# A change to a kernel

A Trainium2 kernel in raw Bass. Each change is traced through the code before it is run; then its result is given, and at the end why.

## The inputs

From the reference program:

~~~python
kernel_name = 'mk_adaln_attn_ffn_d4_seqx_r8_a2a9c1'
~~~

The reference program's inputs, by name, type and shape:

~~~text
x: float32 [4, 256, 256]
fside_BxSxS_0: float32 [4, 256, 256]
cond_512: float32 [4, 64]
L0_cond_w: float32 [256]
L0_cond_u: float32 [256]
L0_attn_w_qkv: float32 [256, 768]
L0_attn_b_qkv: float32 [768]
L0_attn_w_out: float32 [256, 256]
L0_attn_b_out: float32 [256]
L0_cond2_w: float32 [256]
L0_cond2_u: float32 [256]
L0_ffn_gate_w: float32 [16, 256]
L0_ffn_w13: float32 [16, 352, 256]
L0_ffn_w2: float32 [16, 256, 176]
L0_ffn_sw13: float32 [704, 256]
L0_ffn_sw2: float32 [256, 352]
L1_cond_w: float32 [256]
L1_cond_u: float32 [256]
L1_attn_key: float32 [2, 256, 256]
L1_attn_value: float32 [2, 256, 256]
L1_attn_Wqkv: float32 [768, 256]
L1_attn_Wproj: float32 [256, 256]
L1_attn_bproj: float32 [256]
L1_cond2_w: float32 [256]
L1_cond2_u: float32 [256]
L1_ffn_router_w: float32 [8, 256]
L1_ffn_gate_w: float32 [8, 176, 256]
L1_ffn_up_w: float32 [8, 176, 256]
L1_ffn_down_w: float32 [8, 256, 176]
L2_cond_w: float32 [256]
L2_cond_u: float32 [256]
L2_attn_A: float32 [256, 64]
L2_attn_B: float32 [256, 64]
L2_attn_C_w: float32 [256, 256]
L2_attn_C_b: float32 [256]
L2_attn_D_w: float32 [256, 256]
L2_attn_D_b: float32 [256]
L2_attn_log_delta: float32 [256]
L2_cond2_w: float32 [256]
L2_cond2_u: float32 [256]
L2_ffn_w_gate: float32 [1024, 256]
L2_ffn_w_up: float32 [1024, 256]
L2_ffn_w_down: float32 [256, 1024]
L2_ffn_ln_weight: float32 [1024]
L3_cond_w: float32 [256]
L3_cond_u: float32 [256]
L3_attn_Wq: float32 [256, 512]
L3_attn_Wk: float32 [256, 256]
L3_attn_Wv: float32 [256, 256]
L3_attn_Wo: float32 [512, 256]
L3_cond2_w: float32 [256]
L3_cond2_u: float32 [256]
L3_ffn_Wg: float32 [8, 256, 256]
L3_ffn_Wu: float32 [8, 256, 256]
L3_ffn_Wd: float32 [8, 256, 256]
L3_ffn_Ga: float32 [2, 256, 64]
L3_ffn_Gb: float32 [2, 64, 256]
L3_ffn_Ua: float32 [2, 256, 64]
L3_ffn_Ub: float32 [2, 64, 256]
L3_ffn_Da: float32 [2, 256, 64]
L3_ffn_Db: float32 [2, 64, 256]
L3_ffn_Wr: float32 [256, 8]
L3_ffn_temperature: float32 [1]
~~~

## The kernel

This version passes the check below. Parts that the changes do not touch are left out, as marked.

~~~python
from contextlib import ExitStack
import numpy as np
import concourse.bass as bass
from concourse import mybir
F32 = mybir.dt.float32
F32R = mybir.dt.float32r
BF16 = mybir.dt.bfloat16
ALU = mybir.AluOpType
ACT = mybir.ActivationFunctionType
AX = mybir.AxisListType
P = 128
B, T, C = 4, 256, 256
N = B * T
KC = C // P
HALF = N // 2
# ... lines 16 to 27 left out
G_SLOT = (0, 3, 1, 0, 2, 3, 1, 2)
UNITS = ([(0, 0)] + [u for b in range(B) for u in ((0, b + 1), (1, b)) if u != (0, B)]
# ... lines 30 to 34 left out
def build(nc, io, out):
    ctx = ExitStack()
    with ctx:
# ... lines 38 to 48 left out
        G = sb("G", [P, 4, KC, N])
# ... lines 50 to 86 left out
        w_gu_hi = sb("w_gu_hi", [P, 2, 512], F32R)
# ... lines 88 to 132 left out
        wkv_exp = sem("wkv_exp")
# ... lines 134 to 147 left out
        def decay_act(act, o):
            n, b = UNITS[o]
# ... lines 150 to 158 left out
        def scan_dve(dve, back, ch, o):
            n, b = UNITS[o]
            if o and not back:
                dve.wait_ge(g_done, o)
                dve.wait_ge(wkv_row, o if o < A3.made else o + 1)
# ... lines 164 to 180 left out
        def den_dve(dve, o, e=None):
            n, b = UNITS[o]
            tok = slice(b * T, b * T + T)
            e = wkv_e[:, :, :] if e is None else e[:, :, tok]
            dve.wait_ge(wkv_exp, o + 1)
# ... lines 186 to 190 left out
        def by_ln(o):
            n = UNITS[o][0]
# ... lines 193 to 204 left out
        def quotient_dve(dve, o):
            n, b = UNITS[o]
# ... lines 207 to 214 left out
            dve.scalar_tensor_tensor(out=G[:, G_SLOT[n], :, b * T:b * T + T], in0=wkv_num[:, :, :],
# ... lines 216 to 218 left out
            den = wkv_y[:, ch, 1, :]
            dve.wait_ge(wkv_den, o + 1)
            dve.reciprocal(den, den).then_inc(wkv_inv, 1)
        def gate_out_dve(dve, o):
            n, b = UNITS[o]
            dve.wait_ge(wkv_inv, inv_at(o) + 2)
            dve.wait_ge(wkv_summed, o + 1)
            dve.scalar_tensor_tensor(out=G[:, G_SLOT[n], :, b * T:b * T + T], in0=wkv_y[:, :, 1, :], scalar=1e8,
                                     in1=wkv_num[:, :, :], op0=ALU.min, op1=ALU.mult).then_inc(g_done, 1)
        def scale_act(act, ch, o):
            n, b = UNITS[o]
            act.wait_ge(wkv_fwd, 2 * o + ch + 1)
            y = wkv_y[:, ch, :, 0:T - 1]
# ... lines 232 to 237 stand in the diff
                if o:
                    act.wait_ge(g_done, o)
            else:
                act.wait_ge(wkv_ev, o)
            if o:
                act.wait_ge(setup_a, (6, 7, 9, 10)[b])
                for ch in range(KC):
                    last = side_exp_act(act, wkv_e[:, ch, :], ch, n, b)
            else:
                for ch in range(KC):
                    last = act.activation(wkv_e[:, ch, :], side[:, ch, b * T:b * T + T], ACT.Exp, bias=wu[:, 1, ch, n:n + 1])
            last.then_inc(wkv_exp, 1)
        def sum_pool(pool, o):
# ... lines 251 to 265 left out
        lora_sb = G[0:64, 0, :, 0:768]
        wq_raw = G[:, 2, :, :].rearrange("p a b -> p (a b)")
# ... lines 268 to 374 left out
        def setup_act(act):
# ... lines 376 to 391 left out
            act.preload_act_table_set("natural_log_exp_and_others")
# ... lines 393 to 480 left out
        n_gated = sem("n_gated")
        n_proj = sem("n_proj")
# ... lines 483 to 485 left out
        n_vproj = sem("n_vproj")
# ... lines 487 to 502 left out
        class SoftmaxAttention:
# ... lines 504 to 506 left out
            def __init__(self, name, gate, units, x_ready, x_value, first, causal):
                self.name, self.gate, self.units = name, gate, units
                self.x_ready, self.x_value = x_ready, x_value
                self.first, self.causal = first, causal
# ... lines 511 to 519 left out
            def proj_pe(self, pe, b, n):
                f = self.first + b
                if n == 0:
                    pe.wait_ge(n_gated, f + 1)
# ... lines 524 to 527 left out
                if n == 2 and b == 0 and not self.causal:
                    pe.wait_ge(F0.x_done, 4)
# ... lines 530 to 536 left out
                mm.then_inc(n_proj, 1)
            def values_pe(self, pe, b):
                pe.wait_ge(n_added, 4 * (self.first + b) + 1)
# ... lines 540 to 543 left out
                mm.then_inc(n_vproj, 1)
            def heads(self, p):
                return ((i, (2 * p + i) // 4, slice(SLOT * ((2 * p + i) % 4), SLOT * ((2 * p + i) % 4) + SLOT)) for i in range(2))
            def scores_pe(self, pe, b, p):
                f = self.first + b
# ... lines 549 to 560 left out
            def turn_pe(self, pe, b, g):
                f = self.first + b
# ... lines 563 to 579 left out
            def scores_t_pe(self, pe, b, g):
                i = 4 * (self.first + b) + g
# ... lines 582 to 590 left out
            def mix_pe(self, pe, b, g):
                f = self.first + b
# ... lines 593 to 607 left out
            def sums_pe(self, pe, b):
                f = self.first + b
# ... lines 610 to 616 left out
            def spread_pe(self, pe, b, half):
                f = self.first + b
# ... lines 619 to 635 left out
            def tanh_act(self, act):
                if not self.causal:
# ... lines 638 to 641 left out
                    act.preload_act_table_set("natural_log_exp_and_others")
            def inputs(self, b):
                return hb if self.causal else G[:, G_SLOT[self.gate], :, b * T:b * T + T]
            def heads_act(self, act, b, n):
                if self.causal:
                    return
                f, pair = self.first + b, self.PAIRS[n]
                act.wait_ge(n_proj, 4 * f + n + 1)
# ... lines 650 to 659 left out
            def exp_act(self, act, b, g):
                i = 4 * (self.first + b) + g
# ... lines 662 to 665 left out
            def ctx_act(self, act, b, half):
                f = self.first + b
# ... lines 668 to 672 left out
            def scale_act(self, act, b, i, ch):
                if i < len(self.units[b]):
                    scale_act(act, ch, self.units[b][i])
            def units_exp_act(self, act, b, i):
                if i < len(self.units[b]):
                    exp_act(act, self.units[b][i])
            def inv_act(self, act, b, i):
                if i < len(self.units[b]):
                    decay_act(act, self.units[b][i] + 1)
                    inv_act(act, self.units[b][i])
            def scan_dve(self, dve, b, i, back, ch):
                if i < len(self.units[b]):
                    scan_dve(dve, back, ch, self.units[b][i])
            def den_dve(self, dve, b, i):
                if i < len(self.units[b]):
                    den_dve(dve, self.units[b][i])
            def made_dve(self, dve, b, i):
                if i < len(self.units[b]):
                    quotient_dve(dve, self.units[b][i])
            def gate_dve(self, dve, b):
                g = G[:, G_SLOT[self.gate], :, b * T:b * T + T]
                dve.wait_ge(n_tanh, self.first // 2 + b // 2 + 1)
                dve.wait_ge(g_done, UNITS.index((self.gate, b)) + 1)
                if self.causal and b:
                    dve.wait_ge(n_vproj, b)
                dve.scalar_tensor_tensor(out=hb[:, :, :] if self.causal else g, in0=self.tanh[:, :, b * T:b * T + T], scalar=1.0,
                                         in1=g, op0=ALU.add, op1=ALU.mult).then_inc(n_gated, 1)
            def values_dve(self, dve, b):
                f = self.first + b
                dve.wait_ge(n_vproj, f + 1)
# ... lines 703 to 713 left out
            def rope_dve(self, dve, b, n):
# ... lines 715 to 717 left out
                dve.wait_ge(n_proj, 4 * b + n + 1)
# ... lines 719 to 761 left out
            def max_dve(self, dve, b, p):
                f, g = self.first + b, p // 2
# ... lines 764 to 775 left out
            def add_dve(self, dve, b, g):
                dve.wait_ge(n_turned, 4 * (self.first + b) + g + 1)
                q = qk[:, g, :]
                dve.tensor_tensor(q, bank[7][:, 0:T], q, ALU.add).then_inc(n_added, 1)
            def inv_dve(self, dve, b):
                dve.wait_ge(n_sums, self.first + b + 1)
                dve.reciprocal(self.inv, bank[7][:, 0:T]).then_inc(n_inv, 1)
            def norm_dve(self, dve, b, half):
                dve.wait_ge(n_spread, 2 * (self.first + b) + half + 1)
                m = self.mixed(b)[:, 2 * half:2 * half + 2, :]
                dve.tensor_tensor(m, self.spread_bank(b, half).rearrange("p (g t) -> p g t", g=2), m, ALU.mult).then_inc(n_normed, 1)
            def tail_dve(self, dve, b):
                dve.wait_ge(n_out, self.first + b + 1)
# ... lines 789 to 819 left out
            def sum_pool(self, pool, b, i):
                if i < len(self.units[b]):
                    sum_pool(pool, self.units[b][i])
        class CausalAttention(SoftmaxAttention):
            def pe(self, pe):
# ... lines 825 to 871 left out
                F0.gate_pe(pe, 0, 0)
                self.spread_pe(pe, B - 1, 0)
                F0.up_pe(pe, 0, 0)
                self.spread_pe(pe, B - 1, 1)
                F0.logits_pe(pe, 0)
                self.out_pe(pe, B - 1)
            def act(self, act):
                act.wait_ge(misc_in, 16 * 3)
                self.tanh_act(act)
                for b in range(B):
                    self.units_exp_act(act, b, 0)
                    if b:
                        self.exp_act(act, b - 1, 3)
                    self.scale_act(act, b, 0, 0)
                    self.scale_act(act, b, 0, 1)
# ... lines 887 to 900 stand in the diff
                F0.tanh_act(act, 0)
                self.ctx_act(act, B - 1, 1)
            def dve(self, dve):
                dve.wait_ge(misc_in, 16 * 3)
                dve.wait_ge(n_zeroed, 1)
                self.gate_dve(dve, 0)
                keys_dve(dve)
                self.tables_dve(dve)
                dve.wait_ge(n_tab, 11)
                self.rope_dve(dve, 0, 0)
                self.rope_dve(dve, 0, 1)
                for b in range(B):
                    self.max_dve(dve, b, 0)
# ... lines 914 to 942 left out
                    if b:
                        self.tail_dve(dve, b - 1)
                    self.scan_dve(dve, b, 1, True, 0)
                    self.add_dve(dve, b, 3)
                    self.scan_dve(dve, b, 1, True, 1)
                    self.den_dve(dve, b, 1)
                    if b + 1 < B:
                        self.rope_dve(dve, b + 1, 0)
                        self.rope_dve(dve, b + 1, 1)
                    self.made_dve(dve, b, 1)
                F0.gate_h_dve(dve, 0)
                F0.low_h_dve(dve, 0)
# ... lines 955 to 960 stand in the diff
                pe.wait_ge(attn_w[self.name], 32)
                pe.wait_ge(n_zeroed, 2)
                self.proj_pe(pe, 0, 0)
                self.proj_pe(pe, 0, 1)
                for b in range(B):
                    if b:
                        self.scores_t_pe(pe, b - 1, 3)
                        self.mix_pe(pe, b - 1, 2)
                    self.proj_pe(pe, b, 2)
                    self.scores_pe(pe, b, 0)
                    self.proj_pe(pe, b, 3)
                    self.scores_pe(pe, b, 1)
# ... lines 973 to 1013 left out
            def out_pe(self, pe, tb, sources):
                if sources[0] == 0 and tb == 0:
                    pe.wait_ge(n_maxed, 8 * (self.first + B))
                if sources[-1] == B - 1:
                    pe.wait_ge(n_normed, 2 * (self.first + B) - 1 + tb // 2)
                else:
                    pe.wait_ge(n_normed, 2 * (self.first + B) - 2)
# ... lines 1021 to 1026 left out
            def act(self, act):
# ... lines 1028 to 1030 left out
                for b in range(B):
# ... lines 1032 to 1040 left out
                    if b == 0:
                        act.wait_ge(n_gated, self.first + B)
# ... lines 1043 to 1045 left out
                    self.exp_act(act, b, 2)
                    self.scale_act(act, b, 1, 0)
                    self.ctx_act(act, b, 0)
                    self.scale_act(act, b, 1, 1)
                    self.units_exp_act(act, b, 1)
                    if b + 1 < B:
                        self.heads_act(act, b + 1, 0)
                        self.heads_act(act, b + 1, 1)
                    if b + 1 == B:
                        self.exp_act(act, b, 3)
                    self.inv_act(act, b, 1)
                    if b == B - 2:
                        for p in (0, 1):
# ... lines 1059 to 1064 stand in the diff
                for b in range(B):
                    self.max_dve(dve, b, 0)
                    self.scan_dve(dve, b, 0, False, 0)
                    if b == 0:
                        self.gate_dve(dve, 1)
                    self.max_dve(dve, b, 1)
                    self.scan_dve(dve, b, 0, False, 1)
                    self.max_dve(dve, b, 2)
                    self.scan_dve(dve, b, 0, True, 0)
                    self.add_dve(dve, b, 0)
                    self.max_dve(dve, b, 3)
                    self.scan_dve(dve, b, 0, True, 1)
                    if b == 0:
# ... lines 1078 to 1129 left out
        class CappedAttention:
            PAIRS = (0, 2, 1, 3)
            WIDE = 384
            def __init__(self, gate, made, x_ready, x_value):
                self.gate, self.made = gate, made
# ... lines 1135 to 1279 left out
            def act(self, act):
                self.gate_act(act, 0)
                act.wait_ge(mixer_step, 10)
                decay_act(act, self.made)
                exp_act(act, self.made)
                for n in range(3):
                    self.heads_act(act, 0, n)
                for b in range(B):
# ... lines 1288 to 1292 left out
                    scale_act(act, 0, self.made + b)
                    self.exp_act(act, b, 1)
                    scale_act(act, 1, self.made + b)
# ... lines 1296 to 1306 left out
                    if b + 1 < B:
                        decay_act(act, self.made + b + 1)
                        exp_act(act, self.made + b + 1)
                F3.tanh_act(act, 0)
                self.ctx_act(act, B - 1, 3)
            def gate_dve(self, dve, b):
                dve.wait_ge(c_tanh, b + 1)
                if b == 0:
                    dve.wait_ge(g_done, UNITS.index((self.gate, B - 1)) + 1)
                dve.scalar_tensor_tensor(out=hb[:, :, :], in0=hb[:, :, :], scalar=1.0,
                                         in1=G[:, G_SLOT[self.gate], :, b * T:b * T + T], op0=ALU.add, op1=ALU.mult)\
# ... lines 1318 to 1351 left out
            def dve(self, dve):
# ... lines 1353 to 1356 left out
                for b in range(B):
                    if b + 1 < B:
                        self.gate_dve(dve, b + 1)
                    o = self.made + b
# ... lines 1361 to 1384 left out
            def pool(self, pool):
                for b in range(B):
                    for g in range(GROUPS):
# ... lines 1388 to 1394 left out
                        if g == 2:
                            sum_pool(pool, self.made + b)
# ... lines 1397 to 1408 left out
            sem("ffn_gu_hi"),
# ... lines 1410 to 1413 left out
            sem("ffn_up_mm"),
# ... lines 1415 to 1424 left out
        class Experts:
            PERIOD = 10
            def __init__(self, name, gate, order, plain, experts, rows, units, unit_from, x_ready, x_value, route_at, sources, before, k):
                self.before = before
                self.name, self.gate, self.order, self.plain, self.E, self.rows = name, gate, order, plain, experts, rows
                self.chunks = len(order)
                self.units, self.unit_from, self.x_ready, self.x_value, self.route_at = units, unit_from, x_ready, x_value, route_at
                self.sources = sources
                s = lambda n: sem(f"{name}_ffn_{n}")
                self.tanh, self.gated, self.hi, self.lo, self.logits, self.c_turned, self.c_copied, self.c_out, self.x_done = ffn_sems
                self.r_step, self.r_act = s("r_step"), s("r_act")
                self.w_in, self.c_in = [s("w_in0"), s("w_in1")], [s("c_in0"), s("c_in1")]
                (self.gu_hi, self.gu_lo, self.d_hi, self.d_lo, self.gate_mm, self.up_mm, self.down, self.silu, self.act_hi,
                 self.mul, self.act_lo, self.weighted) = chunk_sems
                self.k = k
                self.loaded = 2 if name == "L3" else plain
                self.c0 = before.c0 + before.chunks if before is not None else 0
                self.w0 = before.w0 + before.chunks - before.plain if before is not None else 0
                self.turn_banks = (0, 1) if plain else (5, 6)
                self.logit_bank = bank[7 if name == "L3" else 4]
                first = c_rows[:, 0, :].rearrange("p (k t) -> p k t", k=KC) if name == "L3" else h[:, :, 0:HALF]
# ... lines 1446 to 1451 stand in the diff
                r0 = self.order[p] * P
                return [(max(e * self.rows, r0) - r0, min((e + 1) * self.rows, r0 + P) - r0, e)
                        for e in range(self.E) if e * self.rows < r0 + P and (e + 1) * self.rows > r0]
            def c_loads(self, p):
                return 16 * sum(len(self.pieces(q)) for q in range(self.loaded, p + 1) if q % 2 == p % 2)
            def load_w(self, sp, p):
                if p >= 2:
                    sp.wait_ge(self.d_lo, self.c0 + p - 1)
                    sp.wait_ge(self.gu_lo, self.c0 + p - 1)
                sp.dma_start(w_raw[:, p % 2, :], self.sources(self.order[p])).then_inc(self.w_in[p % 2], 16)
            def load_c(self, sp, p):
                if p >= self.plain + 2:
# ... lines 1464 to 1473 left out
            def sp(self, sp):
# ... lines 1475 to 1482 left out
                for p in range(self.loaded, self.plain + 2):
                    self.load_c(sp, p)
                for p in range(3, self.chunks + 1):
                    if p > self.plain + 2:
# ... lines 1487 to 1491 left out
                            if p == TERNARY[i] + 3:
                                wq_sum_sp(sp, i)
                            if p == TERNARY[i] + 4:
                                wq_back_sp(sp, i)
                            if p == TERNARY[i] + 8 and i < 2:
                                wq_load_sp(sp, i + 1)
            def three(self, pe, o, w_hi, w_lo, r_hi, r_lo, start, stop):
                pe.matmul(o, w_hi, r_hi, start=start, stop=False)
                pe.matmul(o, w_lo, r_hi, start=False, stop=False)
                return pe.matmul(o, w_hi, r_lo, start=False, stop=stop)
            def gate_pe(self, pe, p, half):
                L = self
# ... lines 1504 to 1517 stand in the diff
            def rows_pe(self, pe, p, half, n):
                tok = slice(half * HALF, half * HALF + HALF)
                for kc in range(KC):
                    w = slice((2 * n + kc) * P, (2 * n + kc) * P + P)
                    mm = self.three(pe, bank[2 * half + n][:, :], w_gu_hi[:, p % 2, w], w_gu_lo[:, p % 2, w],
                                    h_hi[:, kc, tok], h_lo[:, kc, tok], kc == 0, kc == KC - 1)
                return mm
            def gate_up_pe(self, pe, p, half):
                self.gate_pe(pe, p, half)
                self.up_pe(pe, p, half)
            def down_pe(self, pe, p, half):
                L, slot = self, p % 2
                if half == 0:
                    pe.wait_ge(L.d_lo, L.c0 + p + 1)
                if p == 0 and half == 0:
                    pe.wait_ge(L.r_step, 1 if L.name != "L3" else 2)
                    if not L.plain:
                        pe.wait_ge(L.c_copied, 2 * L.k + 2)
                pe.wait_ge(L.act_lo, L.count(p, half))
# ... lines 1537 to 1553 left out
            def turn_pe(self, pe):
                L, E = self, self.E
                if L.plain:
                    pe.wait_ge(L.act_lo, L.count(1, 0))
# ... lines 1558 to 1561 left out
                                          route[:, 0, (half * 4 + tt) * E:(half * 4 + tt + 1) * E], ident[:, :])
                    mm.then_inc(L.c_turned, 1)
            def first_weights_pe(self, pe):
                pe.wait_ge(self.c_copied, 2 * self.k + 2)
                for half in range(2):
                    pe.matmul(bank[FIRST_BANKS[half]][:, :], one_row[0:1, :], c_t[0:1, half * HALF:half * HALF + HALF],
                              start=True, stop=True).then_inc(first_mm, 1)
            def first_weights_act(self, act, half):
                act.wait_ge(first_mm, half + 1)
                act.activation(c_rows[:, 1, half * HALF:half * HALF + HALF], bank[FIRST_BANKS[half]][:, :], ACT.Copy)\
                   .then_inc(first_copied, 1)
            def pe(self, pe):
                L = self
# ... lines 1575 to 1587 stand in the diff
                    L.turn_pe(pe)
                    L.down_pe(pe, 1, 0)
                    pe.wait_ge(L.c_copied, 2 * L.k + 2)
                    L.gate_up_pe(pe, 2, 0)
                    L.gate_up_pe(pe, 2, 1)
                    L.down_pe(pe, 1, 1)
                else:
                    if L.name == "L1":
                        L.turn_pe(pe)
                    L.gate_up_pe(pe, 1, 0)
                    L.gate_up_pe(pe, 1, 1)
                    if L.name == "L3":
                        L.turn_pe(pe)
# ... lines 1601 to 1603 left out
                    L.gate_pe(pe, 2, 1)
                    L.down_pe(pe, 0, 0)
                    if L.name == "L3":
                        pe.wait_ge(first_copied, 2)
                    L.down_pe(pe, 0, 1)
                for p in range(3 if L.plain else 2, L.chunks):
                    for half in range(2):
                        if p > 2:
                            L.gate_pe(pe, p, half)
                        L.up_pe(pe, p, half)
                        L.down_pe(pe, p - 1, half)
                for half in range(2):
                    L.down_pe(pe, L.chunks - 1, half)
# ... lines 1617 to 1636 stand in the diff
                    act.wait_ge(self.down, self.count(p - 1, half))
                act.activation(act_hi[:, half, :], self.product(p, half), ACT.Copy).then_inc(self.act_hi, 1)
            def extra_act(self, act, p, half):
                unit, i, _ = self.at(p, half)
                if unit is not None and i == 4:
                    scale_act(act, 0, unit)
                    scale_act(act, 1, unit)
                if unit is not None and i == 8 and unit + 1 < A3.made:
                    decay_act(act, unit + 1)
                if self.name == "L0":
                    for t in range(3):
                        if p == TERNARY[t]:
                            ternary_abs_act(act, t, half)
                        if p == TERNARY[t] + 5:
                            ternary_act(act, t, half)
# ... lines 1652 to 1657 stand in the diff
                else:
                    act.wait_ge(L.x_ready, L.x_value)
                act.activation(L.h[half], x[:, :, half * HALF:half * HALF + HALF], ACT.Tanh, scale=0.5).then_inc(L.tanh, 1)
            def split_h_act(self, act, half):
                act.wait_ge(self.gated, 2 * self.k + half + 1)
                act.activation(h_hi[:, :, half * HALF:half * HALF + HALF], self.h[half], ACT.Copy).then_inc(self.hi, 1)
            def act(self, act):
                L, n = self, self.chunks
                L.split_h_act(act, 0)
                if L.name != "L1":
# ... lines 1668 to 1687 stand in the diff
                        L.copies_act(act)
                    L.silu_act(act, 1, 0)
                    L.split_gu_act(act, 2)
                    L.silu_act(act, 1, 1)
                    if L.name == "L3":
                        L.copies_act(act)
                    L.hi_act(act, 0, 0)
                    if L.name == "L3":
                        L.first_weights_act(act, 0)
                    L.hi_act(act, 0, 1)
                    if L.name == "L3":
                        L.first_weights_act(act, 1)
# ... lines 1700 to 1711 stand in the diff
                    L.split_d_act(act, p)
                    if p + 1 < n:
                        L.split_gu_act(act, p + 1)
                    L.hi_act(act, p - 1, 1)
                    L.extra_act(act, p, 0)
                    L.silu_act(act, p, 1)
                    L.hi_act(act, p, 0)
                    L.extra_act(act, p, 1)
                L.hi_act(act, n - 1, 1)
            def copies_act(self, act):
                L = self
                for half in range(2):
                    act.wait_ge(L.c_turned, 2 * L.k + half + 1)
                    act.activation(c_t[0:L.E, half * HALF:half * HALF + HALF], bank[L.turn_banks[half]][0:L.E, :], ACT.Copy)\
                       .then_inc(L.c_copied, 1)
            def at(self, p, half):
                k, i = divmod(4 * (p - self.unit_from) + 2 * half, self.PERIOD)
                unit = self.units[k] if 0 <= k < len(self.units) else None
                return unit, i, self.units[k - 1] if 0 < k <= len(self.units) else None
# ... lines 1731 to 1738 left out
            def sum_pool(self, pool, p, half):
                unit, i, _ = self.at(p, half)
                if unit is not None and i == 8:
                    sum_pool(pool, unit)
# ... lines 1743 to 1755 left out
            def gates_dve(self, dve, p, half, k):
                unit, i, before = self.at(p, half)
# ... lines 1758 to 1760 left out
                if unit is not None:
                    if point in (1, 2):
                        scan_dve(dve, False, point - 1, unit)
                    if point in (5, 6):
                        scan_dve(dve, True, point - 5, unit)
                    if point == 7:
                        den_dve(dve, unit, G[:, G_SLOT[UNITS[unit][0]], :, :])
                    if point in (8, 9):
                        inv_dve(dve, point - 8, unit)
# ... lines 1770 to 1777 left out
            def product(self, p, half):
                return bank[2 * half + 1][:, :] if p or self.plain else act_m[:, half, :]
            def weigh_dve(self, dve, p, half):
                L, m = self, self.product(p, half)
                if p < L.plain:
                    return
                weights = c_rows[:, p % 2, half * HALF:half * HALF + HALF]
                if p >= L.loaded:
                    if half == 0:
                        dve.wait_ge(L.c_in[p % 2], L.c_loads(p))
                elif p == 0:
                    dve.wait_ge(first_mm, half + 1)
                    weights = bank[FIRST_BANKS[half]][:, :]
# ... lines 1791 to 1807 stand in the diff
                dve.wait_ge(L.act_hi, L.count(p, half))
                dve.tensor_tensor(act_lo[:, half, :], L.product(p, half), act_hi[:, half, :].bitcast(F32), ALU.subtract)\
                   .then_inc(L.act_lo, 1)
            def gate_h_dve(self, dve, half):
                L = self
                dve.wait_ge(L.tanh, 2 * L.k + half + 1)
                dve.wait_ge(g_done, UNITS.index((L.gate, 2 * half + 1)) + 1)
                dve.scalar_tensor_tensor(out=L.h[half], in0=L.h[half], scalar=1.0,
                                         in1=G[:, G_SLOT[L.gate], :, half * HALF:half * HALF + HALF],
                                         op0=ALU.add, op1=ALU.mult).then_inc(L.gated, 1)
            def low_h_dve(self, dve, half):
                L, tok = self, slice(half * HALF, half * HALF + HALF)
                dve.wait_ge(L.gated, 2 * L.k + half + 1)
                dve.wait_ge(L.hi, 2 * L.k + half + 1)
                dve.tensor_tensor(h_lo[:, :, tok], L.h[half], h_hi[:, :, tok].bitcast(F32), ALU.subtract).then_inc(L.lo, 1)
            def dve(self, dve):
# ... lines 1824 to 1840 stand in the diff
                            L.gates_dve(dve, 0, half, k)
                    for half in range(2):
                        L.weigh_dve(dve, 0, half)
                    for half in range(2):
                        L.lo_dve(dve, 0, half)
                        L.weigh_dve(dve, 1, half)
                        L.mul_dve(dve, 1, half)
                        L.gates_dve(dve, 1, half, 0)
                    L.lo_dve(dve, 1, 0)
                    for half in range(2):
                        L.gates_dve(dve, 1, half, 1)
                assert L.steps == L.route_steps, L.steps
                for p in range(2, L.chunks):
                    for half in range(2):
                        L.weigh_dve(dve, p, half)
                        L.lo_dve(dve, p - 1 + half, 1 - half)
                        L.mul_dve(dve, p, half)
                        L.gates_dve(dve, p, half, 0)
                        L.gates_dve(dve, p, half, 1)
                L.lo_dve(dve, L.chunks - 1, 1)
                for half in range(2):
                    dve.wait_ge(L.down, L.count(L.chunks - 1, half))
# ... lines 1863 to 1936 left out
            def route1_dve(self, dve):
                L, do, tb = self, lambda ins: self.done(dve, ins), self.tab
                if L.name == "L0":
                    dve.wait_ge(L.r_act, 1)
                    do(dve.tensor_tensor(tb(4), tb(3), tb(2), ALU.mult))
                    do(dve.tensor_reduce(route_s[:, 2, :], tb(3), AX.X, ALU.add))
                    do(dve.tensor_reduce(route_s[:, 3, :], tb(4), AX.X, ALU.add))
                    do(dve.scalar_tensor_tensor(out=route_s[:, 4, :], in0=route_s[:, 2, :], scalar=1e-20, in1=route_s[:, 3, :],
                                                op0=ALU.mult, op1=ALU.add))
                    do(dve.reciprocal(route_s[:, 5, :], route_s[:, 4, :]))
                    do(dve.tensor_tensor(tb(0), tb(4), L.per(5), ALU.mult))
                elif L.name == "L3":
                    do(dve.tensor_tensor(tb(2), tb(5), L.kth(1), ALU.is_gt))
                    do(dve.tensor_tensor(tb(3), tb(5), L.kth(1), ALU.is_equal))
                    L.count_dve(dve, 6, 3)
                    do(dve.tensor_tensor(route_s[:, 3, :], L.top[:, :, 0], L.top[:, :, 1], ALU.is_gt))
                    do(dve.tensor_scalar(route_s[:, 3, :], route_s[:, 3, :], -1.0, 2.5, ALU.mult, ALU.add))
                    do(dve.tensor_tensor(tb(6), tb(6), L.per(3), ALU.is_lt))
                    do(dve.tensor_tensor(tb(6), tb(6), tb(3), ALU.mult))
                    do(dve.tensor_tensor(tb(2), tb(2), tb(6), ALU.add))
                    do(dve.tensor_tensor(tb(5), tb(5), tb(2), ALU.mult))
                    do(dve.tensor_reduce(route_s[:, 4, :], tb(5), AX.X, ALU.add))
                    do(dve.tensor_scalar(route_s[:, 4, :], route_s[:, 4, :], 1e-8, None, ALU.max))
# ... lines 1960 to 1967 left out
                    do(dve.tensor_reduce(route_s[:, 0, :], tb(4), AX.X, ALU.add))
                    do(dve.tensor_scalar(route_s[:, 0, :], route_s[:, 0, :], 1e-8, None, ALU.max))
                    do(dve.reciprocal(route_s[:, 3, :], route_s[:, 0, :]))
                    do(dve.tensor_tensor(tb(0), tb(4), L.per(3), ALU.mult))
            def route_act(self, act):
                L, tb = self, self.tab
                if L.name == "L0":
                    act.wait_ge(L.r_step, 10)
                    act.activation(tb(3), tb(3), ACT.Exp).then_inc(L.r_act, 1)
                elif L.name == "L1":
                    act.wait_ge(L.r_step, 10)
                    act.activation(route_s[:, 0, :], route_s[:, 0, :], ACT.Tanh, scale=0.5).then_inc(L.r_act, 1)
# ... lines 1980 to 1985 stand in the diff
            @property
            def route_steps(self):
                return dict(L0=24, L1=15, L3=39)[self.name]
        cd_w = sem("cd_w")
        mixer_tanh = sem("mixer_tanh")
        mixer_gated = sem("mixer_gated")
        mixer_mm = sem("mixer_mm")
        mixer_sig = sem("mixer_sig")
        mixer_step = sem("mixer_step")
        mixer_x = sem("mixer_x")
        C_B, D_B, LOG_DELTA, DECAY, AB = (slice(KC * i, KC * i + KC) for i in range(5))
        def mixer_pe(pe):
            pe.wait_ge(cd_w, 16)
            for half in range(2):
                tok = slice(half * HALF, half * HALF + HALF)
                pe.wait_ge(mixer_gated, half + 1)
                for m in range(KC):
                    for col, first in ((C, 4), (0, 0)):
                        if half == 0 and m and first == 0:
                            pe.wait_ge(lora_add, 10)
                        for kc in range(KC):
                            mm = pe.matmul(bank[first + 2 * m + half][:, :], w_attn[:, kc, col + m * P:col + m * P + P],
                                           h[:, kc, tok], start=(kc == 0), stop=(kc == KC - 1))
                        mm.then_inc(mixer_mm, 1)
        def mixer_act(act):
# ... lines 2011 to 2017 left out
            act.wait_ge(wkv_bwd, 2 * A3.made)
# ... lines 2019 to 2026 left out
        def mixer_gate_dve(dve, half):
            tok = slice(half * HALF, half * HALF + HALF)
            dve.wait_ge(mixer_tanh, half + 1)
            dve.scalar_tensor_tensor(out=h[:, :, tok], in0=h[:, :, tok], scalar=1.0, in1=G[:, G_SLOT[4], :, tok],
                                     op0=ALU.add, op1=ALU.mult).then_inc(mixer_gated, 1)
        def mixer_dve(dve):
# ... lines 2033 to 2036 left out
            for half in range(2):
# ... lines 2038 to 2046 left out
                dve.wait_ge(wkv_row, A3.made)
# ... lines 2048 to 2088 left out
        def bit_gate_dve(dve, half):
            tok = slice(half * HALF, half * HALF + HALF)
            dve.wait_ge(bit_tanh, half + 1)
            dve.scalar_tensor_tensor(out=h[:, :, tok], in0=h[:, :, tok], scalar=1.0, in1=G[:, G_SLOT[5], :, tok],
# ... lines 2093 to 2156 left out
        def bit_act(act):
# ... lines 2158 to 2165 left out
            def silu(t):
# ... lines 2167 to 2185 left out
            silu(0)
            copy_q(1)
            squares(0)
            silu(1)
            squares(1)
            round_up(0)
            silu(2)
            for t in range(TILES):
                if t + 2 < TILES:
                    squares(t + 2)
                if t + 3 < TILES:
                    silu(t + 3)
# ... lines 2198 to 2334 left out
        F0 = Experts("L0", 1, list(range(22, 25)) + list(range(22)), 3, 16, 176, list(range(8, 16)), 3, n_x_done, B, 0,
                     lambda c: io["L0_w"][c], None, 0)
        A1 = OpenAttention("L1", 2, ((16, 17), (18, 19), (20, 21), (22, 23)), F0.x_done, 2, B, False)
        F1 = Experts("L1", 3, list(range(11)), 0, 8, 176, list(range(24, 28)), 0, n_x_done, 2 * B, 1,
                     lambda c: io["L1_w"][c], F0, 1)
# ... lines 2340 to 2345 left out
        def _(sp):
            setup_sp(sp)
            F0.prefetch_sp(sp)
# ... lines 2349 to 2351 left out
            F0.sp(sp)
# ... lines 2353 to 2385 left out
        def _(act):
            setup_act(act)
            A0.act(act)
            F0.act(act)
# ... lines 2390 to 2396 left out
        def _(dve):
            setup_dve(dve)
            A0.dve(dve)
            F0.dve(dve)
# ... lines 2401 to 2409 left out
        def _(pe):
            A0.pe(pe)
            F0.pe(pe)
# ... lines 2413 to 2420 left out
        def _(pool):
            setup_pool(pool)
            A0.pool(pool)
            F0.pool(pool)
# ... lines 2425 to 2447 left out
def rope_tables():
    tab = np.zeros((SLOT, 4, T), np.float32)
    tab[:, 0] = 1.0
    for first, dims in ((0, 4), (2, 32)):
        freq = (1.0 / np.float32(10000.0) ** (np.arange(0, dims, 2, dtype=np.float32) / np.float32(dims))).astype(np.float32)
        angle = (np.arange(T, dtype=np.float32)[None, :] * freq[:, None]).astype(np.float32)
        half = dims // 2
        tab[0:half, first], tab[half:dims, first] = np.cos(angle), np.cos(angle)
        tab[0:half, first + 1], tab[half:dims, first + 1] = -np.sin(angle), np.sin(angle)
# ... lines 2457 to 2499 left out
    half = 176
# ... lines 2501 to 2520 left out
~~~

## The check

Each version is built for the chip and then run in the instruction-level simulator with its race detector on. The run must end, and the outputs must be finite and agree with the reference within bounds. A version can fail by a data race, a semaphore race, a deadlock, NaN or inf, wrong values, a read of memory that it has not written, or a refusal by the build. The simulator fills memory that was never written with NaN and refuses most reads of bytes that still belong to an earlier tile.

## Change 1, to the kernel above

~~~diff
--- before.py
+++ after.py
@@ -232,6 +232,12 @@
             act.activation(y, y, ACT.Identity, scale=keep[:, ch, n * B + b:n * B + b + 1]).then_inc(wkv_scaled, 1)
         def side_exp_act(act, to, ch, n, b):
             return act.activation(to, side[:, ch, b * T:b * T + T], ACT.Exp, bias=wu[:, 1, ch, n:n + 1], scale=gscale[:, 2, b:b + 1])
+        def gate_exps_act(act, n, batches):
+            for b in batches:
+                for ch in range(KC):
+                    last = side_exp_act(act, G[:, G_SLOT[n], ch, b * T:b * T + T], ch, n, b)
+            if batches[-1] == B - 1:
+                last.then_inc(wkv_exp, B)
         def exp_act(act, o):
             n, b = UNITS[o]
             if by_ln(o):
@@ -887,14 +893,23 @@
                     if b:
                         self.ctx_act(act, b - 1, 1)
                     self.exp_act(act, b, 0)
+                    if b == B - 1:
+                        gate_exps_act(act, 2, (0, 1))
                     if b == 0:
                         act.wait_ge(n_gated, self.first + 1)
                     self.inv_act(act, b, 0)
                     self.exp_act(act, b, 1)
+                    if b == B - 1:
+                        gate_exps_act(act, 2, (2, 3))
                     self.exp_act(act, b, 2)
+                    if b == B - 1:
+                        act.wait_ge(n_gated, B)
+                        gate_exps_act(act, 3, (0, 1))
                     self.scale_act(act, b, 1, 0)
                     self.scale_act(act, b, 1, 1)
                     self.ctx_act(act, b, 0)
+                    if b == B - 1:
+                        gate_exps_act(act, 3, (2, 3))
                     self.units_exp_act(act, b, 1)
                     self.inv_act(act, b, 1)
                 self.exp_act(act, B - 1, 3)
@@ -955,6 +970,8 @@
                 self.inv_dve(dve, B - 1)
                 self.norm_dve(dve, B - 1, 0)
                 self.norm_dve(dve, B - 1, 1)
+                F0.mul_dve(dve, 0, 0)
+                F0.lo_dve(dve, 0, 0)
                 self.tail_dve(dve, B - 1)
         class OpenAttention(SoftmaxAttention):
             def pe(self, pe):
@@ -1059,6 +1076,9 @@
                             F1.split_gu_act(act, p)
                             F1.split_d_act(act, p)
                 self.ctx_act(act, B - 1, 1)
+                act.wait_ge(n_proj, 4 * (self.first + B))
+                act.wait_ge(n_vproj, self.first + B)
+                gate_exps_act(act, 6, range(B))
                 F1.tanh_act(act, 0)
             def dve(self, dve):
                 dve.wait_ge(n_zeroed, 2)
@@ -1446,6 +1466,8 @@
                 self.h = (first, h[:, :, HALF:N])
             def count(self, p, half):
                 return 2 * (self.c0 + p) + half + 1
+            def made(self, p, half):
+                return 2 * half + p + 1 if self.plain and p < 2 else self.count(p, half)
             def weights(self, p, half):
                 return 2 * (self.w0 + p - self.plain) + half + 1
             def pieces(self, p):
@@ -1504,14 +1526,14 @@
                 if half == 0:
                     pe.wait_ge(L.gu_lo, L.c0 + p + 1)
                 if p:
-                    pe.wait_ge(L.silu if p == 2 and not L.plain else L.mul, L.count(p - 1, half))
+                    pe.wait_ge(L.silu if p == 2 and not L.plain else L.mul, L.made(p - 1, half))
                 else:
                     pe.wait_ge(L.lo, 2 * L.k + half + 1)
                 L.rows_pe(pe, p, half, 0).then_inc(L.gate_mm, 1)
             def up_pe(self, pe, p, half):
                 L = self
                 if p:
-                    pe.wait_ge(L.mul, L.count(p - 1, half))
+                    pe.wait_ge(L.mul, L.made(p - 1, half))
                 if p > (0 if L.plain else 1):
                     pe.wait_ge(L.act_lo, L.count(p - 1, half))
                 L.rows_pe(pe, p, half, 1).then_inc(L.up_mm, 1)
@@ -1575,13 +1597,13 @@
                 if L.name != "L0":
                     L.logits_pe(pe, 0)
                 if L.name == "L0":
+                    L.gate_up_pe(pe, 1, 0)
                     L.logits_pe(pe, 1)
                 else:
                     L.gate_up_pe(pe, 0, 0)
                     L.logits_pe(pe, 1)
                 L.gate_up_pe(pe, 0, 1)
                 if L.plain:
-                    L.gate_up_pe(pe, 1, 0)
                     L.down_pe(pe, 0, 0)
                     L.gate_up_pe(pe, 1, 1)
                     L.down_pe(pe, 0, 1)
@@ -1617,20 +1639,20 @@
             def split_gu_act(self, act, p):
                 act.wait_ge(self.w_in[p % 2], 16 * (p // 2) + 16)
                 if p >= 2:
-                    act.wait_ge(self.up_mm, self.count(p - 2, 1))
+                    act.wait_ge(self.up_mm, self.made(p - 2, 1))
                 act.activation(w_gu_hi[:, p % 2, :], w_raw[:, p % 2, 0:512], ACT.Copy).then_inc(self.gu_hi, 1)
             def split_d_act(self, act, p):
                 if p >= 2:
                     act.wait_ge(self.down, self.count(p - 2, 1))
                 act.activation(w_d_hi[:, p % 2, :], w_raw[:, p % 2, 512:768], ACT.Copy).then_inc(self.d_hi, 1)
             def silu_act(self, act, p, half):
-                act.wait_ge(self.gate_mm, self.count(p, half))
+                act.wait_ge(self.gate_mm, self.made(p, half))
                 if p:
-                    act.wait_ge(self.mul, self.count(p - 1, half))
+                    act.wait_ge(self.mul, self.made(p - 1, half))
                 act.activation(act_s[:, half, :], bank[2 * half][:, :], ACT.Silu).then_inc(self.silu, 1)
             def hi_act(self, act, p, half):
                 if p or self.plain:
-                    act.wait_ge(self.mul, self.count(p, half))
+                    act.wait_ge(self.mul, self.made(p, half))
                 else:
                     act.wait_ge(self.weighted, self.weights(p, half))
                 if p:
@@ -1652,6 +1674,7 @@
             def tanh_act(self, act, half):
                 L = self
                 if half == 0:
+                    act.preload_act_table_set("silu_and_others")
                     act.wait_ge(L.x_ready, L.x_value - B // 2)
                     if L.name == "L0":
                         act.wait_ge(n_tab, 11)
@@ -1668,20 +1691,17 @@
                     for p in (0, 1):
                         L.split_gu_act(act, p)
                         L.split_d_act(act, p)
-                for unit in L.units[::B]:
-                    g = UNITS[unit][0]
-                    if g == 3:
-                        act.wait_ge(n_gated, B)
-                    if g == 6:
-                        act.wait_ge(n_gated, 2 * B)
-                    for b in range(B):
-                        for ch in range(KC):
-                            last = side_exp_act(act, G[:, G_SLOT[g], ch, b * T:b * T + T], ch, g, b)
-                    last.then_inc(wkv_exp, B)
+                if L.plain:
+                    L.silu_act(act, 0, 0)
+                    L.hi_act(act, 0, 0)
                 L.tanh_act(act, 1)
+                if not L.plain:
+                    L.silu_act(act, 0, 0)
                 L.split_h_act(act, 1)
-                L.route_act(act)
-                L.silu_act(act, 0, 0)
+                if L.plain:
+                    L.silu_act(act, 1, 0)
+                else:
+                    L.route_act(act)
                 L.silu_act(act, 0, 1)
                 if not L.plain:
                     if L.name == "L1":
@@ -1700,12 +1720,11 @@
                     L.extra_act(act, 1, 0)
                     L.hi_act(act, 1, 0)
                 else:
-                    L.hi_act(act, 0, 0)
-                    L.silu_act(act, 1, 0)
                     L.split_gu_act(act, 2)
                     L.hi_act(act, 0, 1)
+                    L.hi_act(act, 1, 0)
+                    L.route_act(act)
                     L.silu_act(act, 1, 1)
-                    L.hi_act(act, 1, 0)
                     L.copies_act(act)
                 for p in range(2, n):
                     L.silu_act(act, p, 0)
@@ -1791,17 +1810,17 @@
                 else:
                     dve.wait_ge(first_copied, half + 1)
                 if p:
-                    dve.wait_ge(L.up_mm, L.count(p, half))
+                    dve.wait_ge(L.up_mm, L.made(p, half))
                 else:
-                    dve.wait_ge(L.mul, L.count(p, half))
+                    dve.wait_ge(L.mul, L.made(p, half))
                 dve.tensor_tensor(m, m, weights, ALU.mult).then_inc(L.weighted, 1)
             def mul_dve(self, dve, p, half):
                 L = self
                 if p == 0 or p < L.plain:
-                    dve.wait_ge(L.up_mm, L.count(p, half))
+                    dve.wait_ge(L.up_mm, L.made(p, half))
                 else:
                     dve.wait_ge(L.weighted, L.weights(p, half))
-                dve.wait_ge(L.silu, L.count(p, half))
+                dve.wait_ge(L.silu, L.made(p, half))
                 dve.tensor_tensor(L.product(p, half), bank[2 * half + 1][:, :], act_s[:, half, :], ALU.mult).then_inc(L.mul, 1)
             def lo_dve(self, dve, p, half):
                 L = self
@@ -1824,17 +1843,17 @@
                 L = self
                 L.gate_h_dve(dve, 1)
                 L.low_h_dve(dve, 1)
+                L.mul_dve(dve, 1 if L.plain else 0, 0)
                 L.route0_dve(dve)
-                L.mul_dve(dve, 0, 0)
-                L.route1_dve(dve)
-                L.mul_dve(dve, 0, 1)
                 if L.plain:
-                    L.lo_dve(dve, 0, 0)
-                    L.mul_dve(dve, 1, 0)
+                    L.mul_dve(dve, 0, 1)
                     L.lo_dve(dve, 0, 1)
+                    L.lo_dve(dve, 1, 0)
+                    L.route1_dve(dve)
                     L.mul_dve(dve, 1, 1)
-                    L.lo_dve(dve, 1, 0)
                 else:
+                    L.route1_dve(dve)
+                    L.mul_dve(dve, 0, 1)
                     L.route2_dve(dve)
                     for half in range(2):
                         for k in range(2):
@@ -1980,6 +1999,7 @@
                 else:
                     act.wait_ge(L.r_step, 2)
                     act.activation(tb(2), tb(1), ACT.Tanh, scale=0.5).then_inc(L.r_act, 1)
+                    act.preload_act_table_set("exp_and_others")
                     act.wait_ge(L.r_step, 7)
                     act.activation(tb(5), tb(4), ACT.Exp, scale=-1.0 / 0.3)
                     act.activation(tb(4), tb(4), ACT.Exp, scale=-1.0 / 0.1).then_inc(L.r_act, 1)
~~~

### Trace

1. Hunks.
 - Hunk 1 adds `gate_exps_act(n, batches)`: ACT writes `G[:, G_SLOT[n], ch, ...]`, and `wkv_exp` rises by `B` after the last batch.
 - Hunk 2 calls it for n=2 and n=3 in A0's ACT loop at b=3.
 - Hunk 3 puts `F0.mul_dve(0,0)` and `lo_dve(0,0)` before `tail_dve(B-1)` in A0.
 - Hunk 4 calls it for n=6 at A1's end, behind `n_proj` and `n_vproj` waits.
 - Hunk 5 adds `made(p, half)`.
 - Hunks 6 to 13 use it for `gate_mm`, `up_mm`, `mul` and `silu`, reorder PE, ACT and DVE around chunks 0 and 1 (banks 0 to 3, `act_s`, `act_hi`, `act_lo`), drop the old exp loop, and add two table preloads.

2. Counting of `made`. F0 has `plain=3`, `c0=0`, so made gives (0,0)=1, (1,0)=2, (0,1)=3, (1,1)=4. The PE order is `gate_pe(0,0)`/`up_pe(0,0)` in A0, then (1,0), (0,1), (1,1): this matches `gate_mm` and `up_mm`. ACT silu order is (0,0), (1,0), (0,1), (1,1). DVE mul order is (0,0), (1,0), (0,1), (1,1). All four agree. From p=2, `count(2,0)`=5 follows 4. F1 has plain 0, so made equals count.

3. Semaphores left on `count`: `act_hi`, `act_lo`, `down`. hi order: (0,0), (0,1), (1,0), then (1,1) in the p=2 trip, which counts 1, 2, 3, 4. lo order: (0,0) in A0, (0,1), (1,0), then `lo_dve(1,1)` in the p=2 trip. down order: (0,0), (0,1), (1,0), (1,1). Each matches `2*p+half+1`.

4. Is there a cycle at the end of A0? DVE now needs `up_mm>=1` and `silu>=1` before `tail_dve(3)`. PE issues gate(0,0), spread 0, up(0,0), spread 1, logits 0, out. Gate needs `lo>=1`, given by `low_h_dve(0)` earlier on DVE, which needs `hi` from `split_h_act(0)`, first in F0.act. ACT then splits chunks 0 and 1 (for p<2 only `w_in` is waited for), then silu(0,0), then hi(0,0) on `mul>=1`. The `lo_dve(0,0)` wait on `act_hi>=1` follows. ACT's `tanh_act(1)`, which needs `n_x_done` from the tail, stands after hi(0,0). Out on PE does not wait for gate(1,0). So tail is reached; the body of the prefetch DMAs is left out.

5. The rest of chunks 0 and 1, by hand.
 - PE gate_up(1,0): `gu_lo>=2`, `mul>=1`, `act_lo>=1`, all met by A0's DVE part.
 - ACT after tanh(1), split_h(1): silu(1,0) on `gate_mm>=2`. DVE gate_h(1), low_h(1), then mul(1,0) on `up_mm>=2`, `silu>=2`.
 - PE logits(1), gate_up(0,1) on `lo>=2`, down(0,0) on `act_lo>=1` and `r_step>=1`. DVE route0 follows mul(1,0), so r_step arrives.
 - ACT silu(0,1), split_gu(2) on `up_mm>=3`: neither needs hi(0,1). DVE mul(0,1) on `up_mm>=3`, `silu>=3`.
 - hi(0,1) on `mul>=3`; hi(1,0) on `mul>=2`, `down>=1`. lo(0,1), lo(1,0) on 2, 3.
 - route_act on `r_step>=10`, then route1 on `r_act>=1`. silu(1,1) on `gate_mm>=4`, from gate_up(1,1) with `mul>=3`, `act_lo>=2`. mul(1,1) closes it.
 - The only printed `r_act` wait for L0 is in route1; route0's body is left out, so whether it too waits on ACT cannot be read.

6. Buffer reuse. Does gate(1,0) overwrite bank 0 early? silu(0,0) precedes mul(0,0), and `mul>=1` is waited for. Bank 1 still holds the product read by hi and lo: `act_lo>=1` guards up(1,0). `act_s[:,0]` is rewritten by silu(1,0) after `mul>=1`. `act_hi[:,0]` is rewritten by hi(1,0) after `down>=1`, and that down waited for lo(0,0). `act_lo[:,0]` follows through `act_hi>=3`. Chunk 0's slot of `w_gu_hi` is rewritten at `up_mm>=3`, exactly (0,1). The PSUM page makes two engines in one bank and quadrant an error; each handover here has a completion semaphore.

7. `turn_pe` writes banks 0 and 1 once `act_lo>=3`. Previously lo(1,0) came after route1 on DVE; now it comes before. Could the transposes read `route` too early? A wait on the route steps would have to stand in lines 1558 to 1561, which are left out. F1's call has no `act_lo` wait, so its route must be ordered there or nowhere; the shared path thus points to an explicit wait. This stays an unseen line.

8. `wkv_exp` order. `den_dve(7)` waits for 8. If unit 7's exp came after the +4, this wait would be met falsely. UNITS gives (0,0), (0,1), (1,0), (0,2), (1,1), (0,3), (1,2), (1,3); A0's own `gate_dve(0)` needs unit 0 before the loop, so the batches make (1,2), (3,4), (5,6), (7): in b=3 only one unit, since (0,4) is excluded. That also explains `if i < len(self.units[b])`. Unit 7's exp is at the top of b=3, before both calls; the later `units_exp_act(b, 1)` is empty. Values: 8, then 12, then 16. A1 units 16 to 23 then reach 24, all issued before A1's end call, which makes 28. The A0 unit tuple itself is not printed.

9. Operands and slots. `side_exp_act` needs `side`, `gscale` for b=0..3: unit 7's `setup_a` wait is 10, the largest, earlier on ACT. n=3 is slot 0, gate 0's slot: its readers are the A0 `gate_dve` calls, whose causal output is `hb`, and `n_gated>=4` follows all four. gate_dve(3) must precede proj(3,0), hence rope(3) at the end of b=2, so no block at b=3. n=2 is slot 1; no printed A0 line touches it. Unit 7 writes slot 3.

10. n=6 is slot 1, where A1 keeps its gated input in place and PE reads it. `n_proj>=32` is the sixteenth projection of A1 (A0 gave 16), `n_vproj>=8` its fourth value product. Both lie before the mix that `ctx_act(B-1,1)` follows, and the projections followed `gate_dve`. The removed `n_gated` 2*B wait is thereby covered.

11. F1 and F3: silu(0,0) before split_h(1) needs only gate(0,0), which needs `lo` of half 0. mul(0,0) before route0 needs no route value. DVE low_h(1) gets `hi` from split_h(1), which does not wait on mul. No loop. The preloads change only the active table; the ScalarE page says a load is put before each activation that needs one, and `exp_and_others` is a listed set. The page does not list `silu_and_others`.

12. Weighing. No printed line fails. Risks are unseen: aliases of `act_*` with A0's buffers, slot 1's earlier users, the turn's route wait. The riskiest new access is the n=6 exp over A1's input in slot 1, closed by `act.wait_ge(n_proj, 4 * (self.first + B))` with the `n_vproj` wait. The forecast is a pass.

Verdict before the run: it passes the check (chance of passing: 77 in 100).

### Result

The version passed the check.

## Why change 1 passed

A near version failed with a data race:

~~~text
RaceCondition: Single-core race (core 0)
WRITE(w_gu_hi) without proper synchronization with prior op READ(w_gu_hi) which is PE instruction #673, but this WRITE is only synchronized with PE instructions through #670.
Prior Instruction I-5727 :  PE Matmult out=[dt.float32@bank_set+1536:[[4096, 128], [1, 512]]] in=[dt.float32r@h_lo_set+512:[[2048, 128], [1, 512]], dt.float32r@w_gu_hi_set+256:[[1024, 128], [1, 128]]] start_tensor_calc=False stop_tensor_calc=False tile_size=(128, 128) tile_position=(0, 0) 
[cut]
~~~

From that version to this one (the hunks that bear on the fault; 4 others are left out):

~~~diff
--- before.py
+++ after.py
@@ -1467,4 +1467,6 @@
             def count(self, p, half):
                 return 2 * (self.c0 + p) + half + 1
+            def made(self, p, half):
+                return 2 * half + p + 1 if self.plain and p < 2 else self.count(p, half)
             def weights(self, p, half):
                 return 2 * (self.w0 + p - self.plain) + half + 1
@@ -1638,5 +1640,5 @@
                 act.wait_ge(self.w_in[p % 2], 16 * (p // 2) + 16)
                 if p >= 2:
-                    act.wait_ge(self.up_mm, self.count(p - 2, 1))
+                    act.wait_ge(self.up_mm, self.made(p - 2, 1))
                 act.activation(w_gu_hi[:, p % 2, :], w_raw[:, p % 2, 0:512], ACT.Copy).then_inc(self.gu_hi, 1)
             def split_d_act(self, act, p):
~~~

The change makes PE run F0's chunk 1, half 0 (`L.gate_up_pe(pe, 1, 0)`) before chunk 0, half 1. `up_mm`, `gate_mm`, `mul` and `silu` only count, so their value 2 now means (1,0), and (0,1) is 3. `count(0, 1)` is still 2. The line that keeps this right is `return 2 * half + p + 1 if self.plain and p < 2 else self.count(p, half)`, which gives 1, 2, 3, 4 in the new order.

The place that breaks most easily is `split_gu_act(act, 2)`, which rewrites `w_gu_hi[:, 0, :]`. With `made(0, 1)` it waits for `up_mm` 3, the last up product of chunk 0. In the near version it waited for `count(0, 1)` = 2, reached by (1,0), while (0,1) could still read slot 0.

The message fits: the unordered read is a PE matmul of `w_gu_hi_set+256` (slot 0, first up block), with `h_lo_set+512` (second half) into `bank_set+1536` (bank 3, the up bank of half 1). The writer's instruction is cut off; likely it is this split. The rule, that a counting wait means whichever increments came first, comes from the code; the message shows the result.

The trace in hindsight. The forecast was right. Step 2 decided it with the order 1, 2, 3, 4, and step 6 named the very access: `w_gu_hi` "is rewritten at `up_mm>=3`, exactly (0,1)". Step 12 ranked another place, the n=6 exponentials, as riskiest; the near version failed at the weight slot. Step 1 miscounts the hunks: the diff has fourteen, and the second table preload (`exp_and_others`) is in the fourteenth, not within 6 to 13. In step 5, "all met by A0's DVE part" is shown for `mul` and `act_lo` only, since no printed line increments `gu_lo`. Step 7 rested on left-out lines of `turn_pe`, step 5 on the unprinted `route0_dve`, step 8 on the unprinted A0 unit tuple, and step 9 on unprinted users of slot 1. The pass settles these for the simulator's run only; nothing about the chip was run.

To carry over. When a change reorders the producers of counting semaphores, recompute each wait's number from the new issue order, above all the waits that free a buffer slot for rewriting; leave the formula only for semaphores whose order did not change.
